# Two-layer decoder with latent attention, cross-attention and low-bit feed-forward weights

A Trainium2 kernel in Tile, and a series of changes to it. Each change is traced through the code, then its result is given.

The kernel runs sixteen batch items through a two-layer decoder, with `NS = 5` sets of per-stage tiles in pool `own` that the items share in turn. Each item is a generator, `stages`, and three more generators fold the value weights, build bias terms and quantise weights. A loop in Python asks every `Run` for its start on a modelled `clock` and, among those within 0.3 of the earliest, steps the one with the lowest age. Inside `tc.manual_schedule` the instructions of each listed engine keep the order in which these steps emit them. Tile adds the semaphores and the waits for slots, while `free` tokens such as `wv` and `bt` hold a step back until the work it reads has been emitted.

## The inputs

The reference program's inputs, by name, type and shape:

~~~text
x: float32 [16, 128, 256]
ctx_1024: float32 [16, 128, 256]
mask_Bx1x1xS2_if1: int32 [16, 1, 1, 128]
L0_attn_c_attn_w: float32 [768, 256]
L0_attn_c_attn_b: float32 [768]
L0_attn_q2l_w: float32 [32, 16]
L0_attn_q2l_b: float32 [32]
L0_attn_kv2l_w: float32 [32, 16]
L0_attn_kv2l_b: float32 [32]
L0_attn_l2o_w: float32 [16, 32]
L0_attn_l2o_b: float32 [16]
L0_attn_wqk_w: float32 [32, 32]
L0_attn_wqk_b: float32 [32]
L0_attn_cproj_w: float32 [256, 256]
L0_attn_cproj_b: float32 [256]
L0_xattn_Wq: float32 [256, 256]
L0_xattn_bq: float32 [256]
L0_xattn_Wk: float32 [256, 256]
L0_xattn_bk: float32 [256]
L0_xattn_Wv: float32 [256, 256]
L0_xattn_bv: float32 [256]
L0_xattn_ln_gamma: float32 [256]
L0_xattn_ln_beta: float32 [256]
L0_ffn_w_gate: float32 [704, 256]
L0_ffn_w_up: float32 [704, 256]
L0_ffn_w_down: float32 [256, 704]
L1_attn_w_attn: float32 [512, 256]
L1_attn_b_attn: float32 [512]
L1_attn_w_k2: float32 [256, 256]
L1_attn_b_k2: float32 [256]
L1_attn_w_proj: float32 [256, 256]
L1_attn_b_proj: float32 [256]
L1_xattn_Wq: float32 [256, 256]
L1_xattn_bq: float32 [256]
L1_xattn_Wk: float32 [256, 256]
L1_xattn_bk: float32 [256]
L1_xattn_Wv: float32 [256, 256]
L1_xattn_bv: float32 [256]
L1_xattn_Wo: float32 [256, 256]
L1_xattn_bo: float32 [256]
L1_xattn_W1: float32 [256, 1024]
L1_xattn_b1: float32 [1024]
L1_xattn_W2: float32 [1024, 256]
L1_xattn_b2: float32 [256]
L1_xattn_g1: float32 [256]
L1_xattn_be1: float32 [256]
L1_xattn_g2: float32 [256]
L1_xattn_be2: float32 [256]
L1_ffn_weight: float32 [256, 256]
L1_ffn_bias: float32 [256]
~~~

## The kernel

This version passes the check below. Parts that the changes do not touch are left out, as marked.

~~~python
from contextlib import ExitStack
import concourse.bass as bass
import concourse.tile as tile
from concourse import mybir
from concourse.masks import make_causal_mask, make_identity
from concourse._compat import with_exitstack
F32 = mybir.dt.float32
BF16 = mybir.dt.bfloat16
I32 = mybir.dt.int32
U32 = mybir.dt.uint32
AF = mybir.ActivationFunctionType
ALU = mybir.AluOpType
AX = mybir.AxisListType
B, T, D, H, HD, LAT = 16, 128, 256, 16, 16, 32
P = 128
NS = 5
W3 = 3 * 4
VW = HD + 1
FF = 704
NFC = 6
HID = 1024
EPS = 1e-5
COLS = [
# ... lines 24 to 26 left out
ROWS = [
# ... lines 28 to 30 left out
NADD = 3 * 512 + H * VW + D
BIASES = [
# ... lines 33 to 37 left out
NB = 896 + H * VW + D
def _places(parts):
    at, out = 0, {}
    for name, n in parts:
        out[name] = slice(at, at + n)
        at += n
    return out, at
COL, NCOL = _places(COLS)
ROW, NROW = _places(ROWS)
ARRAYS = [
# ... lines 48 to 59 left out
class Clock:
    def __init__(self):
        self.free = dict(PE=0.0, V=0.0, S=0.0, GP=0.0, Q=8.0)
        self.wrote, self.read = {}, {}
        self.mode = self.table = None
        self.last = 0.0
        self.fresh = {}
    def wait(self, out, ins):
        begin = max(self.free["PE"], self.read.get(self.key(out), ("", 0.0))[1] + 0.06)
        return max((self.wrote.get(self.key(i), ("", 0.0))[1] + 0.06 for i in ins), default=0.0) - begin
    @staticmethod
    def key(ap):
        t = getattr(ap, "tensor", None)
        return getattr(t, "name", None) if t is not None else getattr(ap, "name", None)
    def run(self, eng, out, ins, cost, after=0.0):
# ... lines 75 to 86 left out
        self.last = max(self.last, end + after)
    def load(self, out, size, small=False):
        self.free["Q"] += size * P / (0.2e6 if not small else 0.1e6)
        self.wrote[self.key(out)] = ("Q", self.free["Q"])
    def done(self, ap):
        return max(t.get(self.key(ap), ("", 0.0))[1] for t in (self.wrote, self.read))
def _cols(ap):
    n = 1
    for s in ap.shape[1:]:
        n *= s
    return n
class Timed:
    def __init__(self, clock, name, engine):
        self._c, self._n, self._e = clock, name, engine
        self.engine = engine.engine
        self.filler = None
    def fill(self, out, ins):
        bank = self._c.fresh.pop(Clock.key(out), None)
        if bank is None or self.filler is None:
            return
        lhsT, rhs = self.filler
        cost = 512 / 2400.0 * 1.04
        for _ in range(int(0.7 * self._c.wait(out, ins) / cost)):
            self._c.run("PE", bank, (), cost, 0.17)
            self._e.matmul(bank, lhsT=lhsT, rhs=rhs, start=True, stop=True)
    def _cost(self, op, out, ins, silu=False):
        n = max([_cols(out)] + [_cols(i) for i in ins])
        if self._n == "PE":
# ... lines 115 to 145 left out
        if op == "memset":
            return 0.1 + n * 0.0008, 0.0
        return 0.23 + n * 0.0009 + (0.1 if columns else 0), 0.0
    def __getattr__(self, op):
        f = getattr(self._e, op)
        def call(*args, **kw):
            aps = [v for v in list(args) + list(kw.values()) if hasattr(v, "dtype") and hasattr(v, "shape")]
            if self._n == "PE":
                self.fill(aps[0], aps[1:])
            cost, after = self._cost(op, aps[0], aps[1:], AF.Silu in args)
            self._c.run(self._n, aps[0], aps[1:], cost, after)
            return f(*args, **kw)
        return call
@with_exitstack
def decoder_kernel(ctx: ExitStack, tc: tile.TileContext, a: dict, out: bass.AP):
    nc = tc.nc
    clock = Clock()
    V, S, PE, GP = (
        Timed(clock, n, e) for n, e in (("V", nc.vector), ("S", nc.scalar), ("PE", nc.tensor), ("GP", nc.gpsimd))
    )
    const = ctx.enter_context(tc.tile_pool(name="const", bufs=1))
    own = ctx.enter_context(tc.tile_pool(name="own", bufs=1))
    wk = ctx.enter_context(tc.tile_pool(name="wk", bufs=2))
    sm = ctx.enter_context(tc.tile_pool(name="sm", bufs=4))
    ps_s = ctx.enter_context(tc.tile_pool(name="ps_s", bufs=4, space=bass.MemoryType.PSUM))
    ps_p = ctx.enter_context(tc.tile_pool(name="ps_p", bufs=4, space=bass.MemoryType.PSUM))
    w = {}
    def load(name, queue, shape=None, src=None):
        w[name] = const.tile(list(shape or a[name].shape), F32, tag=name, name=name)
        queue.dma_start(out=w[name], in_=a[name] if src is None else src)
        clock.load(w[name], 4 * _cols(w[name]))
    def load_heads(name, at=0, n=H, queue=nc.sync):
        if name not in w:
            w[name] = const.tile([P, 2, a[name].shape[2] // 2], F32, tag=name, name=name)
        src = a[name][:, :, 32 * at : 32 * (at + n)].rearrange("p k (h d) -> p k h d", d=32)
        for kc in range(2):
            queue.dma_start(
                out=w[name][:, kc, HD * at : HD * (at + n)].rearrange("p (h d) -> p h d", d=HD),
                in_=src[:, kc, :, :HD],
            )
            clock.load(w[name], 4 * HD * n, True)
    incoming = {}
    def load_input(b):
        t = wk.tile([P, 2, P], F32, tag="xin", name=f"xT_in_{b}", bufs=3)
        nc.sync.dma_start(out=t, in_=a["xT"][:, :, b * T : (b + 1) * T])
        if b < NS:
            clock.load(t, 8 * P)
        incoming[b] = t
        if b >= 3:
            free[f"in{b}"].append(0.0)
    def raw(pool, tag, shape, src, queue, **kw):
        t = pool.tile(list(shape), F32, tag=tag, name=f"raw_{tag}", **kw)
        queue.dma_start(out=t, in_=src)
        clock.load(t, 4 * _cols(t))
        return t
    load("cols", nc.scalar)
    brow = own.tile([P, NB - 896], F32, tag="A1", name="brow")
    GP.memset(brow, 0.0)
    for g in range(4):
        n = 512 if g < 3 else NB - 896
        nc.scalar.dma_start(
            out=brow[32 * g : 32 * g + 3, :n], in_=a["rows"][:, 512 * g : 512 * g + n].partition_broadcast(3)
        )
    clock.load(brow, 4 * 512 * 12 // P, True)
    load("w_qkv", nc.sync, (P, 2, 2 * D), a["w_qkv"][:, :, : 2 * D])
    load_input(0)
    for name in ("w_q2l", "w_q2l_p"):
        load(name, nc.scalar)
    for name in ("cosT", "sinT"):
        load(name, nc.sync)
    raw_v = raw(wk, "e", (P, 2, D), a["w_qkv"][:, :, 2 * D :], nc.scalar, bufs=8)
    raw_l2o = raw(const, "l2o", (P, 4 * VW), a["w_l2o"], nc.sync)
    for name in ("w_kv2l", "w_kv2l_p", "w_wqk"):
        load(name, nc.sync)
    rows = const.tile([P, NROW - NADD], F32, tag="rows", name="rows")
    nc.gpsimd.dma_start(out=rows, in_=a["rows"][:, NADD:].partition_broadcast(P))
    clock.load(rows, 4 * (NROW - NADD))
    load_input(1)
    load_input(2)
    raws = {"w_gate": [], "w_up": []}
    for name, at, tag, n in (
        ("w_gate", 0, "e", 2), ("w_gate", 2, "A", 2), ("w_gate", 4, "B", 2),
        ("w_up", 0, "C", 2), ("w_up", 2, "D", 2), ("w_up", 4, "t2", 2),
    ):
        src = a[name][:, at : at + n, :]
        if tag in ("e", "t2"):
            t = raw(wk, tag, (P, n, D), src, nc.sync, bufs=8 if tag == "e" else 3)
        else:
            t = raw(own, f"{tag}{NS - 1}", (P, n, D), src, nc.sync)
        raws[name] += [(t, i, at + i) for i in range(0, n, 2)]
    load("w_cproj", nc.sync)
    for name in ("w_x0kv", "w_x0q", "blk"):
        load(name, nc.sync)
    cols = w["cols"]
    def col(name, i=0):
        s = COL[name].start + i
        return cols[:, s : s + 1]
    def row(name):
        at = ROW[name]
        return rows[:, at.start - NADD : at.stop - NADD]
    ident = const.tile([P, P], F32, tag="ident", name="ident")
    make_identity(nc, ident)
    ident_b = const.tile([P, P], BF16, tag="ident_b", name="ident_b")
    GP.tensor_copy(ident_b, ident)
    causal = const.tile([P, P], BF16, tag="causal", name="causal")
    cm = wk.tile([P, P], F32, tag="bd", name="cm", bufs=1)
    GP.memset(cm, 0.0)
    nc.gpsimd.affine_select(
        out=cm, in_=cm, compare_op=ALU.is_ge, fill=-1e30, base=0, pattern=[[-1, P]], channel_multiplier=1
    )
    GP.tensor_copy(causal, cm)
    strict = const.tile([P, P], F32, tag="strict", name="strict")
    GP.memset(strict, 1.0)
    nc.gpsimd.affine_select(
        out=strict, in_=strict, compare_op=ALU.is_gt, fill=0.0, base=0, pattern=[[1, P]], channel_multiplier=-1
    )
    half = const.tile([P, 1], F32, tag="half", name="half")
    GP.memset(half, -0.5)
    unit = const.tile([P, 32], F32, tag="unit", name="unit")
    V.tensor_reduce(unit, ident.rearrange("p (r i) -> p i r", i=32), AX.X, ALU.add)
    pick = const.tile([P, 4], BF16, tag="pick", name="pick")
    pick_f = const.tile([P, 4], F32, tag="pick_f", name="pick_f")
    V.tensor_reduce(pick_f, unit[:, :W3].rearrange("p (i c) -> p c i", c=4), AX.X, ALU.add)
    V.tensor_copy(pick, pick_f)
    group = const.tile([P, 4], F32, tag="group", name="group")
    V.tensor_reduce(group, ident.rearrange("p (g i) -> p g i", i=32)[:, :, :3], AX.X, ALU.add)
    sel = const.tile([P, 4, P], BF16, tag="sel", name="sel")
    V.tensor_copy(sel, group.unsqueeze(2).to_broadcast([P, 4, P]))
    maxima = [const.tile([P, 4, 32], BF16, tag=f"maxima{i}", name=f"maxima{i}") for i in range(2)]
    for t in maxima:
        GP.memset(t, 0.0)
    errors = [const.tile([P, 8, 4, HD], F32, tag=f"errors{i}", name=f"errors{i}") for i in range(2)]
    for t in errors:
        GP.memset(t, 0.0)
    dense = [const.tile([P, P], F32, tag=f"dense{o}", name=f"dense{o}") for o in range(2)]
# ... lines 281 to 286 left out
    parity, parity_half = (const.tile([P, 2], F32, tag=n, name=n) for n in ("parity", "parity_half"))
    for o in range(2):
        V.tensor_reduce(
            parity[:, o : o + 1], ident.rearrange("p (g o d) -> p o g d", o=2, d=HD)[:, o], AX.XY, ALU.add
        )
    GP.tensor_scalar(parity_half, parity, 0.5, None, ALU.mult)
    ones3 = const.tile([P, P], BF16, tag="ones3", name="ones3")
    GP.memset(ones3, 1.0)
    PE.filler = (ident_b, ones3.unsqueeze(1).to_broadcast([P, 4, P]))
    terms = const.tile([P, 1], F32, tag="terms", name="terms")
    GP.memset(terms, 0.0)
    for i, term in enumerate((-998244352.0, -1753088.0, -2560.0)):
        V.scalar_tensor_tensor(terms, unit[:, i : i + 1], term, terms, ALU.mult, ALU.add)
    turns = {}
    def turn(name, n):
        turns[name] = turns.get(name, -1) + 1
        return turns[name] % n
    rings = {}
    def ring(pool, tag, bufs, shape, dtype, name):
        t = pool.tile(shape, dtype, tag=tag, name=name, bufs=bufs)
        held = rings.setdefault(tag, [])
        if len(held) >= bufs:
            old = min(held, key=clock.done)
            held.remove(old)
            clock.read[Clock.key(t)] = ("", clock.done(old))
        held.append(t)
        return t
    def psum(pool, tag, shape, name, dtype=F32):
        t = ring(pool, tag, 4, [P, 512], F32, "ps_" + name)
        clock.fresh[Clock.key(t)] = t[:, :]
        if dtype != F32:
            t = t.bitcast(dtype)
# ... lines 319 to 327 left out
    def bank(shape, name, dtype=F32):
        return psum(ps_p, "p", shape, name, dtype)
    def work(tag, bufs, shape, name, dtype=F32):
        return ring(wk, tag, bufs, shape, dtype, name)
    def mine(s, tag, shape, name, dtype=F32):
        return ring(own, f"{tag}{s}", 1, shape, dtype, name)
    def small(n, tag, name, bufs=4):
        return ring(sm, tag, bufs, [P, n], F32, name)
    later = const.tile([P, 2], F32, tag="later", name="later")
    V.tensor_scalar(later[:, 0:1], unit[:, 0:1], 1.0, None, ALU.subtract)
    V.tensor_tensor(later[:, 1:2], later[:, 0:1], unit[:, 1:2], ALU.add)
    def three_terms(dst, src, n):
        left = src
        for i in range(2):
            t = work("silu", 1, [P, n], "term", BF16)
            S.copy(t, left)
            to = dst if i == 1 else work("fC", 1, [P, n], "left")
            V.scalar_tensor_tensor(to, t, later[:, i : i + 1], left, ALU.mult, ALU.add)
            left = to
    bts = [
        (at, const.tile([P, n], BF16, tag=f"bt{at}", name=f"bt{at}"))
        for at, n in ((0, P), (P, 3 * P), (4 * P, 3 * P), (7 * P, NB - 7 * P))
    ]
    def bt(at, n):
        first, t = [i for i in bts if i[0] <= at][-1]
        return t[:, at - first : at - first + n]
    b1 = COL["b1"].start
    starts = {"qkv": 0, "x0q": COL["x0q"].start, "b1": b1, "b1b": b1 + 4}
    starts.update({(n, o): COL[n].start + o for n in ("a1q", "a1k2", "x1k") for o in range(2)})
    wides = {}
    for i, (name, at) in enumerate(starts.items()):
        if i % 2 == 0:
            pair = mine(NS - 1, ("v", "y", "yT", "x0_", "x1_")[i // 2], [P, 2, P], "wide")
        wides[name] = pair[:, i % 2, :]
        columns = cols[:, at : at + 8 : 2] if isinstance(name, tuple) else cols[:, at : at + 4]
        GP.tensor_copy(
            wides[name].rearrange("p (g i) -> p g i", i=32), columns.unsqueeze(2).to_broadcast([P, 4, 32])
        )
    def bias_block(p, name, spread):
        if spread:
            for o in range(2):
                PE.matmul(p, lhsT=wides[name, o], rhs=dense[o], start=(o == 0), stop=(o == 1))
        else:
            PE.matmul(p, lhsT=wides[name], rhs=ident, start=True, stop=True)
    def bias_blocks(*blocks):
        at, n = blocks[0][0], len(blocks)
        p = bank((n, P), f"bias_{at}")
        for i, (_, name, spread) in enumerate(blocks):
            bias_block(p[:, i, :], name, spread)
        t = work("t2", 3, [P, n * P], f"bias_{at}")
        S.copy(t, p)
        three_terms(bt(at, n * P), t, n * P)
    bias_blocks((0, "qkv", False))
    place = {name: (g, c, n) for name, g, c, n in BIASES}
    three_terms(bt(896, NB - 896), brow, NB - 896)
    g, c, n = place["a1p"]
    twice = bt(c, n)[32 * g : 32 * g + 32, :]
    GP.tensor_scalar(twice, twice, 2.0, None, ALU.mult)
    bl = const.tile([P, H * VW], BF16, tag="bl", name="bl")
    def bias_row(p, name, waits=()):
        PE.fill(p, waits)
        if name == "l2o":
            g, src = 0, bl
        else:
            g, c, n = place[name]
            src = bt(c, n)
        PE.matmul(p, lhsT=sel[:, g, :], rhs=src, start=True, stop=False)
    def moments(h, name):
        st = small(6, "bnst", f"st_{name}")
        V.bn_stats(st, h)
        mv = small(2, "bnmv", f"mv_{name}")
        V.bn_aggr(mv, st)
        ve = small(1, "ve", f"ve_{name}")
        GP.tensor_scalar(ve, mv[:, 1:2], EPS, None, ALU.add)
        r = small(1, "rstd", f"rstd_{name}")
        GP.tensor_tensor(r, ve, half, ALU.pow)
        return mv[:, 0:1], r
    def layernorm(dst, h, name):
        m, r = moments(h, name)
        mr = small(1, "mr_", f"mr_{name}")
        GP.tensor_scalar(mr, m, r, -1.0, ALU.mult, ALU.mult)
        yield "S", mr
        S.activation(dst, h, AF.Identity, bias=mr, scale=r)
    def layernorm_affine(dst, h, g, shift, name):
        m, r = moments(h, name)
        V.scalar_tensor_tensor(h, h, m, row(g), ALU.subtract, ALU.mult)
        yield "V", r, shift
        V.scalar_tensor_tensor(dst, h, r, shift, ALU.mult, ALU.add)
    xs = {}
    def new_x(b, s, name):
        k = turn(f"x{s}", 2)
        return mine(s, f"x{k}_", [P, D], f"x_{name}_{b}")
    def transposed(src, n_chunks, dst, name):
        for c0 in range(0, n_chunks, 4):
            n = min(4, n_chunks - c0)
            t = bank((n, P), f"tr_{name}_{c0}")
            for i in range(n):
                PE.transpose(t[:, i, :], src[:, (c0 + i) * P : (c0 + i + 1) * P], ident)
            S.copy(dst[:, c0 : c0 + n, :], t)
    def project(p, weight, rhs, bias):
        PE.fill(p, [rhs])
        g, c, n = place[bias]
        PE.matmul(p, lhsT=bt(c, P), rhs=sel[:, g : g + n // P, :], start=True, stop=False)
        for c in range(p.shape[1]):
            for kc in range(2):
                PE.matmul(
                    p[:, c, :], lhsT=weight[:, kc, c * P : (c + 1) * P], rhs=rhs[:, kc, :], start=False,
                    stop=(kc == 1 and c == p.shape[1] - 1),
                )
    def product(p, lhsT, weight, name):
        bias_row(p, name, [lhsT])
        n = lhsT.shape[1]
        for c in range(n):
            PE.matmul(p, lhsT=lhsT[:, c, :], rhs=weight[:, c, :], start=False, stop=(c == n - 1))
    def by_groups(ss, lhsT, rhs, start, stop):
        for c in range(4):
            for r in range(4):
                PE.matmul(ss[r][:, c, :], lhsT=lhsT(r, c), rhs=rhs(r, c), start=start, stop=stop and c == 3)
    def quad(name):
        return [psum(ps_s, "s", (4, P), f"{name}_{r}") for r in range(4)]
    def by_parity(dst, p):
        for o in range(2):
            S.activation(dst[:, 2 * o : 2 * o + 2, :], p, AF.Identity, scale=parity[:, o : o + 1])
    def attention(b, s, q, k, v, masked, name):
        nq = q.shape[1]
        pairs = nq == 2
        def begin(ss, transposed_):
            for r in range(4):
                if masked is None:
                    PE.matmul(
                        ss[r], lhsT=ident_b, rhs=causal.unsqueeze(1).to_broadcast([P, 4, P]), start=True, stop=False
                    )
                else:
                    m = masked[32 * r : 32 * r + 3, :]
                    o = ones3[32 * r : 32 * r + 3, :]
                    PE.matmul(
                        ss[r], lhsT=m if transposed_ else o,
                        rhs=(o if transposed_ else m).unsqueeze(1).to_broadcast([3, 4, P]), start=True, stop=False,
                    )
        yield "PE", "quad", q, k
        ss = quad(f"s_{name}")
        begin(ss, False)
        rs = [slice(32 * r, 32 * r + 32) for r in range(4)]
        by_groups(ss, lambda r, c: q[rs[r], c % nq, :], lambda r, c: k[rs[r], c, :], False, True)
        nm = small(16, "nm", f"nm_{name}")
        for r in range(4):
            V.tensor_reduce(nm[:, 4 * r : 4 * r + 4], ss[r], AX.X, ALU.max, negate=True)
        nm = nm.rearrange("p (r c) -> p r c", c=4)
        mx = maxima[turn("maxima", 2)]
# ... lines 477 to 483 left out
        PE.transpose(t, mx.rearrange("p r c -> p (r c)"), ident_b)
        mT = work("mT", 2, [P, P], f"mT_{name}", BF16)
        S.copy(mT, t)
        yield "PE", "quad", "e", mT
        st = quad(f"st_{name}")
        if masked is not None:
            begin(st, True)
        w3 = [slice(32 * r, 32 * r + W3) for r in range(4)]
        PE.fill(st[0], [mT])
# ... lines 493 to 535 left out
    def with_bias(b, s, name, tag):
        t = mine(s, tag, [P, D], f"xb_{name}_{b}")
        GP.tensor_tensor(t, xs[b], row(name), ALU.add)
        return t
    def features(y, s, name):
        yield "PE", "p", y
        yT = mine(s, "yT", [P, 2, P], f"yT_{name}")
        transposed(y, 2, yT, name)
        return yT
    def out_proj(yT, weight, bias, residual, s, name):
        yield "PE", "p", yT
        p = bank((D,), f"op_{name}")
        product(p, yT, weight, bias)
        h = mine(s, "yT", [P, D], f"h_{name}")
        V.tensor_tensor(h, p, residual, ALU.add)
        return h
    def to_grid(dst, src, n, size, top, least, magic, low, name):
        width = n * size
        s3 = src.rearrange("p (n s) -> p n s", s=size)
# ... lines 555 to 563 left out
        V.tensor_tensor(x3, s3, rc.unsqueeze(2).to_broadcast([P, n, size]), ALU.mult)
        st = work("fC" if big else "fc", 1, [P, width], f"fc_{name}")
        V.tensor_scalar(st.bitcast(U32), xn.bitcast(U32), 0x7F800000, None, ALU.bitwise_and)
        V.tensor_scalar(st, st, 1.0, magic, ALU.max, ALU.mult)
        if low is None:
            ab = work("ft", 1, [P, width], f"ft_{name}")
            S.activation(ab, xn, AF.Abs)
            V.scalar_tensor_tensor(xn, ab, -(2.0**-23), xn, ALU.mult, ALU.add)
        V.tensor_tensor(xn, xn, st, ALU.add)
        V.tensor_tensor(xn, xn, st, ALU.subtract)
        V.tensor_tensor(
            dst.rearrange("p (n s) -> p n s", s=size), x3, sc.unsqueeze(2).to_broadcast([P, n, size]), ALU.mult
        )
    def fp4(dst, src, width, name):
        to_grid(dst, src, width // 16, 16, 6.0, 1e-12, 1.5 * 2.0**22, 1.0 - 2.0**-23, name)
    def fp6(dst, src, width, name):
        to_grid(dst, src, width // 32, 32, 7.5, 1e-30, 1.5 * 2.0**20, None, name)
    wv = const.tile([P, 2, H * VW], F32, tag="wv", name="wv")
    def fold_values():
        yield "PE", "p"
        t = bank((4, P), "fold_t")
        for kc in range(2):
            for oc in range(2):
                PE.transpose(t[:, 2 * kc + oc, :], raw_v[:, kc, oc * P : (oc + 1) * P], ident)
        vT = work("e", 8, [P, 4, P], "fold_vT")
        S.copy(vT, t)
        yield "PE", "p"
        t = bank((P,), "fold_k")
        PE.transpose(t, w["w_kv2l"], ident)
        kT = work("fa", 1, [P, P], "fold_kT")
        S.copy(kT, t)
        yield "PE", "p"
        p = bank((4 * VW,), "fold_m")
        PE.matmul(p, lhsT=kT, rhs=raw_l2o, start=True, stop=True)
        m = work("e", 8, [P, 8 * VW], "fold_md")
        GP.memset(m, 0.0)
        S.copy(m[:64, : 4 * VW], p[:64, :])
        S.copy(m[64:, 4 * VW :], p[64:, :])
        yield "PE", "p2"
        for kc in range(2):
            p = bank((H * VW,), f"fold_w{kc}")
            for oc in range(2):
                PE.matmul(
                    p[:, oc * 8 * VW : (oc + 1) * 8 * VW], lhsT=vT[:, 2 * kc + oc, :], rhs=m, start=True, stop=True
                )
            S.copy(wv[:, kc, :], p)
        p = bank((H * VW,), "fold_b")
        for oc in range(2):
            PE.matmul(
                p[:, oc * 8 * VW : (oc + 1) * 8 * VW], lhsT=col("qkv", 4 + oc).to_broadcast([P, P]), rhs=m,
                start=True, stop=False,
            )
            for i in range(2):
                at = (2 * oc + i) * 4 * VW
                PE.matmul(
                    p[:, at : at + 4 * VW], lhsT=col("kv2l").to_broadcast([P, P]), rhs=raw_l2o, start=False, stop=(i == 1)
                )
        V.tensor_tensor(row("l2o"), p, row("l2o"), ALU.add)
        three_terms(bl, row("l2o"), H * VW)
        release("wv", [bl, wv])
    def later_biases():
        for blocks in (
            ((128, "x0q", False), (256, "a1q", True), (384, "a1k2", True)),
            ((512, "x1k", True), (640, "b1", False), (768, "b1b", False)),
        ):
            yield "PE", "p"
            bias_blocks(*blocks)
        release("bt", [t for _, t in bts])
    def values(s, name):
        v = mine(s, "v", [P, H * VW + HD], f"v_{name}")
        GP.memset(v[:, H * VW :], 0.0)
        return v
    def l0_attn(b, s):
        xT = incoming[b]
        xs[b] = new_x(b, s, "in")
        nc.sync.dma_start(out=xs[b], in_=a["x"][b])
        yield "PE", "p", xT
        p = bank((4, P), f"qk_{b}")
        project(p, w["w_qkv"], xT, "qkv")
        qk = mine(s, "A", [P, 4, P], f"qk_{b}")
        S.copy(qk, p)
        cos = w["cosT"].unsqueeze(1).to_broadcast([P, 2, P])
        sin = w["sinT"].unsqueeze(1).to_broadcast([P, 2, P])
        q = mine(s, "B", [P, 4, P], f"q0_{b}")
        k = mine(s, "C", [P, 4, P], f"k0_{b}")
        rot = mine(s, "D", [P, 4, P], f"rot_{b}")
        for what, at, dst in (("q2l", 0, rot), ("kv2l", 2, k)):
            yield "PE", "p2", qk
            ps = [bank((4, P), f"lat{i}_{what}_{b}") for i in range(2)]
            for i in range(2):
                for c in range(2):
                    for half_ in range(2):
                        rs = slice(64 * half_, 64 * half_ + 64)
                        PE.matmul(
                            ps[half_][:, 2 * c + i, :], lhsT=w["w_" + what + ("_p" if i else "")][rs, :],
                            rhs=qk[rs, at + c, :], start=True, stop=True,
                        )
            ro = [work("t2", 3, [P, 4, P], f"rope{i}_{what}_{b}") for i in range(2)]
            for half_ in range(2):
                for i, (bias, tab) in enumerate(((what, cos), (what + "_p", sin))):
                    V.scalar_tensor_tensor(
                        ro[i][:, half_::2, :], ps[half_][:, i::2, :], col(bias), tab, ALU.add, ALU.mult
                    )
            GP.tensor_tensor(dst, ro[0], ro[1], ALU.add)
        yield "PE", "p", rot
        p = bank((4, P), f"qfk_{b}")
        PE.matmul(p, lhsT=w["w_wqk"], rhs=rot, start=True, stop=True)
        S.activation(q, p, AF.Identity, bias=wqk_b, scale=LAT**-0.5)
        yield "PE", "p", "wv", xT
        p = bank((H * VW,), f"v0_{b}")
        product(p, xT, wv, "l2o")
        v = values(s, f"a0_{b}")
        S.copy(v[:, : H * VW], p)
        if b + 3 < B:
            load_input(b + 3)
        y = yield from attention(b, s, q, k, v, None, f"a0_{b}")
        yield "PE", "bt", y
        yT = yield from features(y, s, f"a0_{b}")
        h = yield from out_proj(yT, w["w_cproj"], "cproj", xs[b], s, f"a0_{b}")
        xs[b] = new_x(b, s, "a0")
        yield from layernorm(xs[b], h, f"a0_{b}")
    def context(b, s, name):
        t = mine(s, "ctx", [P, 2, P], f"ctx_{name}_{b}")
        nc.sync.dma_start(out=t, in_=a["ctxT"][:, :, b * T : (b + 1) * T])
        clock.wrote[clock.key(t)] = ("Q", max(clock.free["PE"], clock.free["Q"]) + 2.5)
        return t
    def l0_xattn(b, s, ctx_):
# ... lines 691 to 720 left out
    gu = const.tile([P, 2, 2, FF], F32, tag="gu", name="gu")
    down = const.tile([P, NFC, D], F32, tag="down", name="qw_down")
    wf = const.tile([P, 2, D], F32, tag="qw_f1", name="qw_f1")
    def quantised_weights():
        yield ("V",)
        downs = []
        for which, name in enumerate(("w_gate", "w_up")):
            for t, i, j in raws[name]:
                q = t[:, i : i + 2, :].rearrange("p j d -> p (j d)")
                fp4(q, q, 2 * D, f"{name}_{j}")
                yield "PE", "p"
                p = bank((4, P), f"wt_{name}_{j}")
                for jj in range(2):
                    for kc in range(2):
                        PE.transpose(p[:, 2 * kc + jj, :], q[:, jj * D + kc * P : jj * D + (kc + 1) * P], ident)
                n = min(2 * P, FF - j * P)
                for kc in range(2):
                    S.copy(
                        gu[:, which, kc, j * P : j * P + n],
                        p[:, 2 * kc : 2 * kc + 2, :].rearrange("p j n -> p (j n)")[:, :n],
                    )
                yield ("V",)
            for at, n in ((0, 384), (384, 320)):
                q = mine(NS - 1, "ABCD"[len(downs)], [P, n], f"raw_down_{which}_{at}")
                nc.sync.dma_start(out=q, in_=a["w_down"][:, which, at : at + n])
                downs.append((which, at // P, n, q))
        for j, f0, n, q in downs:
            fp4(q, q, n, f"down_{j}_{f0}")
            yield "PE", "p"
            t = bank((3, P), f"wt_down_{j}_{f0}")
            for f in range(3):
                m = min(P, n - f * P)
                PE.transpose(t[:m, f, :], q[:, f * P : f * P + m], ident)
            if f0 == 0:
                S.copy(down[:, 0:3, j * P : (j + 1) * P], t)
            else:
                S.copy(down[:, 3:5, j * P : (j + 1) * P], t[:, 0:2, :])
                S.copy(down[:64, 5, j * P : (j + 1) * P], t[:64, 2, :])
            yield ("V",)
        release("gu", [gu, down])
        release("place", [gu])
        for j in range(2):
            q = work("t2", 3, [P, D], f"raw_f1_{j}")
            nc.sync.dma_start(out=q, in_=a["w_f1"][:, j, :])
            yield ("V",)
            fp6(q, q, D, f"wf1_{j}")
            yield "PE", "p"
            transposed(q, 2, wf[:, :, j * P : (j + 1) * P], f"wf1_{j}")
# ... lines 769 to 923 left out
    def l1_ffn(b, s):
        yield "V", xs[b]
        q = mine(s, "y", [P, D], f"f1q_{b}")
        fp6(q, xs[b], D, f"f1_{b}")
        qT = yield from features(q, s, f"f1_{b}")
        h = yield from out_proj(qT, wf, "f1", xs[b], s, f"f1_{b}")
        y = mine(s, "y", [P, D], f"out_{b}")
        yield from layernorm(y, h, f"f1_{b}")
        nc.sync.dma_start(out=out[b], in_=y)
    def stages(b, s):
        ctx_ = context(b, s, "")
        yield from l0_attn(b, s)
        yield from l0_xattn(b, s, ctx_)
        yield from l0_ffn(b, s)
        yield from l1_attn(b, s)
        yield from l1_xattn(b, s, ctx_)
        yield from l1_ffn(b, s)
        release(f"place{s}", [xs[b]])
    free = {"e": [0.0, 0.0], "err": [0.0, 0.0], "gu": [], "wv": [], "bt": []}
    for b in range(3, B):
        free[f"in{b}"] = []
    for s in range(NS):
        free[f"place{s}"] = [0.0] if s < NS - 1 else []
    def release(name, tiles):
        if name == "place":
            name = f"place{NS - 1}"
        at = max(clock.done(t) for t in tiles)
        free[name].extend([at] * (B if name in ("gu", "wv", "bt") else 1))
    class Run:
        def __init__(self, age, gen, need):
            self.age, self.gen, self.need, self.ready = age, gen, need, 0.0
        def start(self):
            at = clock.free[self.need[0]]
            tiles = [clock.wrote.get(clock.key(n), ("", 0.0))[1] + 0.06 for n in self.need[1:] if not isinstance(n, str)]
            at = max([at] + (tiles or [self.ready]))
            for n in self.need[1:]:
                if not isinstance(n, str):
                    continue
                if n == "quad" or n[0] == "p" and n in ("p", "p2"):
                    held = sorted(clock.done(t) for t in rings.get("s" if n == "quad" else "p", []))
                    k = 4 if n == "quad" else int(n[1:] or 1)
                    if len(held) == 4:
# ... lines 966 to 970 left out
            return at
        def step(self):
            for n in self.need[1:]:
                if isinstance(n, str) and n in free:
                    free[n].remove(min(free[n]))
            clock.last = 0.0
            self.need = next(self.gen, None)
            self.ready = clock.last
    with tc.manual_schedule(engines={PE.engine, V.engine, S.engine, GP.engine, nc.sync.engine}):
        wqk_b = const.tile([P, 1], F32, tag="wqk_b", name="wqk_b")
        GP.tensor_scalar(wqk_b, col("wqk"), LAT**-0.5, None, ALU.mult)
        for name, at in (("w_a1qk", 0), ("w_a1qk", H), ("w_a1k2", 0)):
            load_heads(name, at)
        load("w_a1p", nc.sync)
        for name in ("w_x1q", "w_x1k"):
            load_heads(name)
        for name in ("w_x1v", "w_x1o", "w_1", "w_2"):
            load(name, nc.sync)
        runs = [Run(-1, fold_values(), ("PE",)), Run(0.7, later_biases(), ("PE",)), Run(0.5, quantised_weights(), ("V",))]
        for b in range(B):
            runs.append(Run(b, stages(b, b % NS), ("PE", f"place{b % NS}") + ((f"in{b}",) if b >= 3 else ())))
        while runs:
            able = [(r.start(), r.age, r) for r in runs]
            able = [r for r in able if r[0] is not None]
            first = min(r[0] for r in able)
            run = min((r for r in able if r[0] <= first + 0.3), key=lambda r: r[1])[2]
            run.step()
            if run.need is None:
                runs.remove(run)
def _arrays(i):
    import numpy as np
    f = np.float32
    def split(m):
        return np.ascontiguousarray(m.reshape(-1, P, m.shape[1]).transpose(1, 0, 2))
    def heads32(m):
        o = np.zeros((H, 32) + m.shape[1:], f)
        o[:, :HD] = m.reshape((H, HD) + m.shape[1:])
        return o.reshape((512,) + m.shape[1:])
    def diag(m, n, times=1):
        r, c = m.shape
        o = np.zeros((n * r, n * c), f)
        for k in range(n):
            o[k * r : (k + 1) * r, k * c : (k + 1) * c] = m
        return np.concatenate([o] * times, 0)
    def ones17(m, one):
        o = np.full(m.shape[:-1] + (H, VW), one, f)
        o[..., :HD] = m.reshape(m.shape[:-1] + (H, HD))
        return o.reshape(m.shape[:-1] + (H * VW,))
    swap = np.arange(LAT) ^ 1
    L0 = {k[8:]: v for k, v in i.items() if k.startswith("L0_attn_")}
    X0 = {k[9:]: v for k, v in i.items() if k.startswith("L0_xattn_")}
    A1 = {k[8:]: v for k, v in i.items() if k.startswith("L1_attn_")}
    X1 = {k[9:]: v for k, v in i.items() if k.startswith("L1_xattn_")}
    inv = (f(1.0) / f(10000.0) ** (np.arange(0, LAT, 2, dtype=f) / f(LAT))).astype(f)
    ang = np.repeat(np.outer(np.arange(T, dtype=f), inv).astype(f), 2, axis=-1)
    sign = np.where(np.arange(LAT) % 2 == 0, f(-1), f(1))
    cosT = np.tile(np.cos(ang).T, (4, 1)).astype(f)
    sinT = np.tile((np.sin(ang) * sign).T, (4, 1)).astype(f)
    blk = np.kron(np.eye(8, dtype=f), np.full((HD, HD), HD**-0.5, f))
    sel = np.zeros((P, 1), f)
    sel[HD::32] = 1.0
    x1q = heads32(X1["bq"]).reshape(4, P).T.copy()
    x1q[HD::32] = HD**0.5
    cols = {
        "qkv": L0["c_attn_b"].reshape(6, P).T,
        "q2l": np.tile(L0["q2l_b"], 4)[:, None], "q2l_p": np.tile(L0["q2l_b"][swap], 4)[:, None],
        "kv2l": np.tile(L0["kv2l_b"], 4)[:, None], "kv2l_p": np.tile(L0["kv2l_b"][swap], 4)[:, None],
        "wqk": np.tile(L0["wqk_b"], 4)[:, None],
        "x0q": X0["bq"].reshape(2, P).T,
        "a1q": heads32(A1["b_attn"][:D]).reshape(4, P).T, "a1k": heads32(A1["b_attn"][D:]).reshape(4, P).T,
        "a1k2": heads32(A1["b_k2"]).reshape(4, P).T,
        "x1q": x1q, "x1k": heads32(X1["bk"]).reshape(4, P).T, "b1": X1["b1"].reshape(8, P).T, "sel": sel,
    }
    rows = {
        "l2o": ones17(np.tile(L0["l2o_b"], H), 1.0), "cproj": L0["cproj_b"],
        "x0kv": np.concatenate([X0["bk"], X0["bv"]]), "x0g": X0["ln_gamma"], "x0b": X0["ln_beta"],
        "a1p": A1["b_proj"], "x1v": ones17(X1["bv"], 1.0), "x1o": X1["bo"], "x1b2": X1["b2"],
        "g1": X1["g1"], "be1": X1["be1"], "g2": X1["g2"], "be2": X1["be2"], "f1": i["L1_ffn_bias"],
    }
    def pad(m):
        o = np.zeros((NFC * P, m.shape[1]), f)
        o[:FF] = m
        return split(o)
# ... lines 1054 to 1076 left out
def kernel(**inputs):
# ... lines 1078 to 1085 left out
    for name, shape in ARRAYS:
# ... lines 1087 to 1089 left out
        args[name] = nc.dram_tensor(f"in_{name}_dram", v.shape, _mybir.dt.from_np(v.dtype), kind="ExternalInput").ap()
    res = nc.dram_tensor("out_0_dram", (B, T, D), F32, kind="ExternalOutput").ap()
# ... lines 1092 to 1096 left out
~~~

## The check

Each version is built for the chip and then run in the instruction-level simulator with its race detector on. The run must end, and the outputs must be finite and agree with the reference within bounds. A version can fail by a data race (a PSUM bank conflict among them), a semaphore race, a deadlock, NaN or inf, wrong values, a read of memory that it has not written, or a refusal by the build. The simulator fills memory that was never written with NaN and refuses most reads of bytes that still belong to an earlier tile. Tile gives a tile its slot at its first write; tiles of one tag take their slots in the order in which the code first writes them, while other ready work may be reordered; a deadlock over slots is found when the kernel is built.

## Change 1, to the kernel above

~~~diff
--- before.py
+++ after.py
@@ -199,14 +199,6 @@
         clock.load(t, 4 * _cols(t))
         return t
     load("cols", nc.scalar)
-    brow = own.tile([P, NB - 896], F32, tag="A1", name="brow")
-    GP.memset(brow, 0.0)
-    for g in range(4):
-        n = 512 if g < 3 else NB - 896
-        nc.scalar.dma_start(
-            out=brow[32 * g : 32 * g + 3, :n], in_=a["rows"][:, 512 * g : 512 * g + n].partition_broadcast(3)
-        )
-    clock.load(brow, 4 * 512 * 12 // P, True)
     load("w_qkv", nc.sync, (P, 2, 2 * D), a["w_qkv"][:, :, : 2 * D])
     load_input(0)
     for name in ("w_q2l", "w_q2l_p"):
@@ -214,9 +206,17 @@
     for name in ("cosT", "sinT"):
         load(name, nc.sync)
     raw_v = raw(wk, "e", (P, 2, D), a["w_qkv"][:, :, 2 * D :], nc.scalar, bufs=8)
-    raw_l2o = raw(const, "l2o", (P, 4 * VW), a["w_l2o"], nc.sync)
+    raw_l2o = raw(own, "D0", (P, 4 * VW), a["w_l2o"], nc.sync)
     for name in ("w_kv2l", "w_kv2l_p", "w_wqk"):
         load(name, nc.sync)
+    brow = own.tile([P, NB - 896], F32, tag="A1", name="brow")
+    GP.memset(brow, 0.0)
+    for g in range(4):
+        n = 512 if g < 3 else NB - 896
+        nc.gpsimd.dma_start(
+            out=brow[32 * g : 32 * g + 3, :n], in_=a["rows"][:, 512 * g : 512 * g + n].partition_broadcast(3)
+        )
+    clock.load(brow, 4 * 512 * 12 // P, True)
     rows = const.tile([P, NROW - NADD], F32, tag="rows", name="rows")
     nc.gpsimd.dma_start(out=rows, in_=a["rows"][:, NADD:].partition_broadcast(P))
     clock.load(rows, 4 * (NROW - NADD))
@@ -379,10 +379,6 @@
         three_terms(bt(at, n * P), t, n * P)
     bias_blocks((0, "qkv", False))
     place = {name: (g, c, n) for name, g, c, n in BIASES}
-    three_terms(bt(896, NB - 896), brow, NB - 896)
-    g, c, n = place["a1p"]
-    twice = bt(c, n)[32 * g : 32 * g + 32, :]
-    GP.tensor_scalar(twice, twice, 2.0, None, ALU.mult)
     bl = const.tile([P, H * VW], BF16, tag="bl", name="bl")
     def bias_row(p, name, waits=()):
         PE.fill(p, waits)
@@ -622,6 +618,11 @@
         three_terms(bl, row("l2o"), H * VW)
         release("wv", [bl, wv])
     def later_biases():
+        yield ("V",)
+        three_terms(bt(896, NB - 896), brow, NB - 896)
+        g, c, n = place["a1p"]
+        twice = bt(c, n)[32 * g : 32 * g + 32, :]
+        GP.tensor_scalar(twice, twice, 2.0, None, ALU.mult)
         for blocks in (
             ((128, "x0q", False), (256, "a1q", True), (384, "a1k2", True)),
             ((512, "x1k", True), (640, "b1", False), (768, "b1b", False)),
@@ -986,7 +987,7 @@
             load_heads(name)
         for name in ("w_x1v", "w_x1o", "w_1", "w_2"):
             load(name, nc.sync)
-        runs = [Run(-1, fold_values(), ("PE",)), Run(0.7, later_biases(), ("PE",)), Run(0.5, quantised_weights(), ("V",))]
+        runs = [Run(-1, fold_values(), ("PE",)), Run(0.7, later_biases(), ("V",)), Run(0.5, quantised_weights(), ("V",))]
         for b in range(B):
             runs.append(Run(b, stages(b, b % NS), ("PE", f"place{b % NS}") + ((f"in{b}",) if b >= 3 else ())))
         while runs:
~~~

The change loads `brow` later, from the GpSimd queue, moves `raw_l2o` from `const` to slot `D0` of `own`, and splits `brow` into terms inside `later_biases`. Two things are to be checked: whether `later_biases` reads `brow` without waiting on work queued behind the `qk` write that takes `A1`, and whether `fold_values` reads `raw_l2o` without waiting on work queued behind the `rot` write that takes `D0`.

`brow` comes from `own.tile` under tag `A1`, which has one slot, and not through `ring`, so `ring` charges the `qk` tile no wait for it. Its last readers are the first `S.copy(t, left)` of `three_terms` and the Vector instruction after it, now emitted behind `yield ("V",)`. Stage 1 writes `A1` with `S.copy(qk, p)`.

`later_biases` (age 0.7) and `quantised_weights` (age 0.5) both start at `clock.free["V"]`, so the lower age steps first and `fp4` of the first `w_gate` tile is charged to Vector. That tile loads 0.66 + 1.31 = 1.97 after `incoming[1]`, and `fp4` adds its passes over 512 columns. Stage 1's `yield "PE", "p", xT` therefore starts sooner and emits `S.copy(qk, p)`. The Trainium skill's PSUM page calls ScalarE's queue strict FIFO. This copy waits for the one `A1` slot, and the copy that reads `brow` stands behind it.

`raw_l2o` is read by PE matmuls of `fold_values`, age -1. The circle lies between two Scalar copies, so no order over `D0` opens it: the kernel deadlocks.

Verdict: it deadlocks.

Result: the version deadlocked.

~~~text
DeadlockException: Deadlock detected!
Tile xT_in_3_457 (needed by I-458, InstDMACopy from kernel.py::190) is waiting for a slot of tag 'xin' of pool 'wk' (bufs=3); all of that tag's slots are held by xT_in_0_77, xT_in_1_105, xT_in_2_107.
Tile qk_1_420 (needed by I-421, InstTensorCopy from kernel.py::157) is waiting for a slot of tag 'A1' of pool 'own' (bufs=1); all of that tag's slots are held by brow_97.
Tile ps_v0_0_450 (needed by I-451, InstMatmult from kernel.py::157) is waiting for a slot of tag 'p' of pool 'ps_p' (bufs=4); all of that tag's slots are held by ps_qfk_0_447, ps_qk_1_410, ps_qk_2_432, ps_wt_w_gate_0_425.
If the tiles on a line above must be live at the same time, raise bufs= for their tag or give some of them another tag.
  line 1093, in kernel: with _tile.TileContext(nc) as tc:
~~~

## Change 2, to the kernel above

~~~diff
--- before.py
+++ after.py
@@ -351,24 +351,17 @@
     def bt(at, n):
         first, t = [i for i in bts if i[0] <= at][-1]
         return t[:, at - first : at - first + n]
-    b1 = COL["b1"].start
-    starts = {"qkv": 0, "x0q": COL["x0q"].start, "b1": b1, "b1b": b1 + 4}
-    starts.update({(n, o): COL[n].start + o for n in ("a1q", "a1k2", "x1k") for o in range(2)})
-    wides = {}
-    for i, (name, at) in enumerate(starts.items()):
-        if i % 2 == 0:
-            pair = mine(NS - 1, ("v", "y", "yT", "x0_", "x1_")[i // 2], [P, 2, P], "wide")
-        wides[name] = pair[:, i % 2, :]
-        columns = cols[:, at : at + 8 : 2] if isinstance(name, tuple) else cols[:, at : at + 4]
-        GP.tensor_copy(
-            wides[name].rearrange("p (g i) -> p g i", i=32), columns.unsqueeze(2).to_broadcast([P, 4, 32])
-        )
+    def wide(columns):
+        t = work("e", 8, [P, P], "wide")
+        GP.tensor_copy(t.rearrange("p (g i) -> p g i", i=32), columns.unsqueeze(2).to_broadcast([P, 4, 32]))
+        return t
     def bias_block(p, name, spread):
+        at = COL["b1"].start + 4 if name == "b1b" else COL[name].start
         if spread:
             for o in range(2):
-                PE.matmul(p, lhsT=wides[name, o], rhs=dense[o], start=(o == 0), stop=(o == 1))
+                PE.matmul(p, lhsT=wide(cols[:, at + o : at + 8 : 2]), rhs=dense[o], start=(o == 0), stop=(o == 1))
         else:
-            PE.matmul(p, lhsT=wides[name], rhs=ident, start=True, stop=True)
+            PE.matmul(p, lhsT=wide(cols[:, at : at + 4]), rhs=ident, start=True, stop=True)
     def bias_blocks(*blocks):
         at, n = blocks[0][0], len(blocks)
         p = bank((n, P), f"bias_{at}")
~~~

The change drops the prebuilt `wides` tiles and has `wide` build each block in a slot of tag `e` just before its matmul. Two things are to be checked: whether every `e` slot that `wide` takes is freed by readers queued ahead of the copy that waits for it, and whether the slices `at + o : at + 8 : 2` pick the same columns as `starts` did.

Tag `e` has 8 slots. Each `wide` copy is read by one matmul, emitted before the next `wide` copy. Otherwise `e` holds `raw_v`, one `w_gate` tile and the two fold tiles, 4 in all, until attention takes some. Attention follows `yield "PE", "p", "wv", xT`, so `fold_values` has emitted its reads by then.

`later_biases` (age 0.7) asks only for PE and a bank. Its first bias step therefore starts no later than stage 1's `yield "PE", "p", xT`, and the lower age wins. Its second waits for the first's Vector work, which stage 1's rope instructions follow, so it also precedes `yield "PE", "p", rot` of stage 1. Stages above 1 are bound in the same way. Only stage 0 can then hold attention tiles, and `yield "PE", "bt", y` keeps it in its first attention. `free["e"]` has two tokens for 8 slots, which allows 4 tiles each; with the `w_gate` tile that is 5. Every copy finds a slot whose readers are emitted ahead of it.

`starts` held `COL[n].start + o`, read as `at : at + 8 : 2`: offsets 0, 2, 4, 6 for `o` = 0 and 1, 3, 5, 7 for `o` = 1. `at + o : at + 8 : 2` yields the same four, and `b1b` keeps its offset of 4.

Verdict: it passes the check.

Result: the version passed the check.

## Change 3, to the kernel above

~~~diff
--- before.py
+++ after.py
@@ -214,9 +214,17 @@
     for name in ("cosT", "sinT"):
         load(name, nc.sync)
     raw_v = raw(wk, "e", (P, 2, D), a["w_qkv"][:, :, 2 * D :], nc.scalar, bufs=8)
-    raw_l2o = raw(const, "l2o", (P, 4 * VW), a["w_l2o"], nc.sync)
+    raw_l2o = raw(own, "D0", (P, 4 * VW), a["w_l2o"], nc.sync)
     for name in ("w_kv2l", "w_kv2l_p", "w_wqk"):
         load(name, nc.sync)
+    brow = own.tile([P, NB - 896], F32, tag="A1", name="brow")
+    GP.memset(brow, 0.0)
+    for g in range(4):
+        n = 512 if g < 3 else NB - 896
+        nc.gpsimd.dma_start(
+            out=brow[32 * g : 32 * g + 3, :n], in_=a["rows"][:, 512 * g : 512 * g + n].partition_broadcast(3)
+        )
+    clock.load(brow, 4 * 512 * 12 // P, True)
     rows = const.tile([P, NROW - NADD], F32, tag="rows", name="rows")
     nc.gpsimd.dma_start(out=rows, in_=a["rows"][:, NADD:].partition_broadcast(P))
     clock.load(rows, 4 * (NROW - NADD))
@@ -622,6 +630,11 @@
         three_terms(bl, row("l2o"), H * VW)
         release("wv", [bl, wv])
     def later_biases():
+        yield ("V",)
+        three_terms(bt(896, NB - 896), brow, NB - 896)
+        g, c, n = place["a1p"]
+        twice = bt(c, n)[32 * g : 32 * g + 32, :]
+        GP.tensor_scalar(twice, twice, 2.0, None, ALU.mult)
         for blocks in (
             ((128, "x0q", False), (256, "a1q", True), (384, "a1k2", True)),
             ((512, "x1k", True), (640, "b1", False), (768, "b1b", False)),
~~~

The change moves `raw_l2o` to slot `D0`, loads `brow` a second time into `A1`, and repeats its `three_terms` and doubling in `later_biases`. Two things are to be checked: whether the last reads of `brow` and `raw_l2o` wait on nothing queued behind the `qk` and `rot` writes that take `A1` and `D0`, and whether the repeated pass leaves `bt` with the same values.

Two tiles named `brow` use tag `A1`, which has one slot. The first is only filled, so the slot passes to the second, to which the name is rebound. That tile is read by the early `three_terms` and again in `later_biases`, through `S.copy(t, left)`. Stage 1's `S.copy(qk, p)` also needs `A1`.

After an empty step `later_biases` (age 0.7) waits at `yield ("V",)`. `quantised_weights` (age 0.5) has the same start, `clock.free["V"]`, and goes first. Its `fp4` reads a tile loaded 1.97 after `incoming[1]` and adds Vector passes over 512 columns, so stage 1's `yield "PE", "p", xT` starts sooner. Scalar thus receives `S.copy(qk, p)` first. It waits for `A1`, held by `brow`, whose last copy is queued behind it on the same queue; the Trainium skill's PSUM page makes that queue strict FIFO. `raw_l2o` has PE readers only and cannot open this circle.

The repeated `three_terms` rewrites `bt(896, NB - 896)` from the same `brow`, and `twice` is doubled once after it, so the values match. The build stops on the `A1` deadlock all the same.

Verdict: it deadlocks.

Result: the version deadlocked.

~~~text
DeadlockException: Deadlock detected!
Tile xT_in_3_475 (needed by I-476, InstDMACopy from kernel.py::190) is waiting for a slot of tag 'xin' of pool 'wk' (bufs=3); all of that tag's slots are held by xT_in_0_83, xT_in_1_111, xT_in_2_113.
Tile qk_1_438 (needed by I-439, InstTensorCopy from kernel.py::157) is waiting for a slot of tag 'A1' of pool 'own' (bufs=1); all of that tag's slots are held by brow_103.
Tile ps_v0_0_468 (needed by I-469, InstMatmult from kernel.py::157) is waiting for a slot of tag 'p' of pool 'ps_p' (bufs=4); all of that tag's slots are held by ps_qfk_0_465, ps_qk_1_428, ps_qk_2_450, ps_wt_w_gate_0_443.
If the tiles on a line above must be live at the same time, raise bufs= for their tag or give some of them another tag.
  line 1105, in kernel: with _tile.TileContext(nc) as tc:
~~~
